# A change to a kernel

A Trainium2 kernel in raw Bass. Each change is traced through the code before it is run; then its result is given, and at the end why.

## The inputs

From the reference program:

~~~python
kernel_name = 'mk_xattn_ffn_d4_seqx_r8_4d8c52'
~~~

The reference program's inputs, by name, type and shape:

~~~text
x: float32 [2, 256, 128]
ctx_1024: float32 [2, 512, 128]
fside_BxS2_0: float32 [2, 512]
L0_xattn_w_out: float32 [128, 128]
L0_xattn_b_out: float32 [128]
L0_ffn_Wg: float32 [128, 8]
L0_ffn_alpha: float32 [8]
L0_ffn_ln_w: float32 [8, 128]
L0_ffn_ln_b: float32 [8, 128]
L0_ffn_fc1_w: float32 [8, 128, 512]
L0_ffn_fc1_b: float32 [8, 512]
L0_ffn_fc2_w: float32 [8, 512, 128]
L0_ffn_fc2_b: float32 [8, 128]
L1_xattn_Wq: float32 [128, 128]
L1_xattn_bq: float32 [128]
L1_xattn_Wk: float32 [128, 128]
L1_xattn_bk: float32 [128]
L1_xattn_Wv: float32 [128, 128]
L1_xattn_bv: float32 [128]
L1_xattn_Wo: float32 [128, 128]
L1_xattn_bo: float32 [128]
L1_ffn_index_b: int32 [256]
L1_ffn_index_t: int32 [256]
L1_ffn_sw1: float32 [64, 128]
L1_ffn_sb1: float32 [64]
L1_ffn_sw2: float32 [64, 128]
L1_ffn_sb2: float32 [64]
L1_ffn_sw3: float32 [128, 64]
L1_ffn_sb3: float32 [128]
L1_ffn_s_ln_g: float32 [64]
L1_ffn_s_ln_b: float32 [64]
L1_ffn_sg_w: float32 [1, 128]
L1_ffn_sg_b: float32 [1]
L1_ffn_eg_w: float32 [8, 128]
L1_ffn_eg_b: float32 [8]
L1_ffn_exp_bias: float32 [8]
L1_ffn_ew1: float32 [8, 64, 128]
L1_ffn_eb1: float32 [8, 64]
L1_ffn_ew2: float32 [8, 64, 128]
L1_ffn_eb2: float32 [8, 64]
L1_ffn_ew3: float32 [8, 128, 64]
L1_ffn_eb3: float32 [8, 128]
L1_ffn_sel_ln_g: float32 [64]
L1_ffn_sel_ln_b: float32 [64]
L2_xattn_Wq: float32 [128, 128]
L2_xattn_Wk: float32 [128, 128]
L2_xattn_Wv: float32 [128, 128]
L2_ffn_clip_x: float32 [1]
L2_ffn_clip_down: float32 [1]
L2_ffn_w_gate: float32 [352, 128]
L2_ffn_w_up: float32 [352, 128]
L2_ffn_w_down: float32 [128, 352]
L3_xattn_Wq: float32 [128, 16, 64]
L3_xattn_bq: float32 [16, 64]
L3_xattn_Wk: float32 [128, 16, 64]
L3_xattn_bk: float32 [16, 64]
L3_xattn_Wv: float32 [128, 16, 64]
L3_xattn_bv: float32 [16, 64]
L3_xattn_Wo: float32 [16, 64, 128]
L3_xattn_bo: float32 [128]
L3_ffn_ln1_w: float32 [128]
L3_ffn_ln2_w: float32 [128]
L3_ffn_wqkv: float32 [192, 128]
L3_ffn_wo: float32 [128, 128]
L3_ffn_gate_w: float32 [8, 128]
L3_ffn_w13: float32 [8, 512, 128]
L3_ffn_w2: float32 [8, 128, 256]
~~~

## The kernel

This version passes the check below. Parts that the changes do not touch are left out, as marked.

~~~python
from contextlib import ExitStack
import numpy as np
import concourse.bass as bass
from concourse import mybir
F32 = mybir.dt.float32
BF16 = mybir.dt.bfloat16
I32 = mybir.dt.int32
U32 = mybir.dt.uint32
ALU = mybir.AluOpType
ACT = mybir.ActivationFunctionType
AX_X = mybir.AxisListType.X
ABSMAX = bass.bass_isa.ReduceOp.absmax
P = 128
NT = 4
T = NT * P
B = 2
SQ = T // B
SK = 512
NK = B * SK
KT = NK // P
H = 16
HD = 8
NPART = 3
PAD = 96
MROW = PAD + 4 * NPART
VW = 32
G = 8
E = 8
F0 = 512
H1 = 64
NU = E + 1
# ... lines 32 to 36 left out
EPS = 1e-5
ROUND = 1.5 * 2.0 ** 23
QMAX = 127.0
NEG = -1e30
CONST = dict(ident=P, mask_n=P, mask_t=P, cos=NT * HD, sin=NT * HD, tokpos=2, eidx=E)
COLS = dict(ln0_w=E, ln0_b=E, fc1_b=E * 4, gcol=5, bq3=8, bk3=8, rms1=1, rms2=1, maskk=KT,
            bsel=5 * NU, fc2_b=P, b9=P)
ROWS = dict(bo0=P, alpha=E, bq1=P, bk1=P, bv1=P, bo1=P, gb=NU, ebias=E, bo3=P,
            clip=2, bv3=1024)
W_A = dict(wo0=P, wg0=E)
W_B = dict(wq1=P, wk1=P, wv1=P, wo1=P)
W_C = dict(w12=NU * P, w3=5 * P)
W_D = dict(wg1=NU, wq2=P, wk2=P, wv2=P, wqkv=192, wo3f=P,
           gate3=E, wo3=8 * P)
def columns(widths):
    at, out = 0, {}
    for name, width in widths.items():
        out[name] = (at, at + width)
        at += width
    return out, at
def mega_kernel(nc, d, out_dram):
    ctx = ExitStack()
    with ctx:
        def sb(name, shape, dt=F32):
            return ctx.enter_context(nc.sbuf_tensor(name, shape, dt))
        def sem(name):
            return ctx.enter_context(nc.semaphore(name))
        def pack(name, widths):
            at, width = columns(widths)
            t = sb(name, [P, width])
            return t, {k: t[:, a:b] for k, (a, b) in at.items()}
# ... lines 68 to 75 left out
        REP = sb("REP", [P, 4 * H * PAD], BF16)
        REPv = REP[:, :].rearrange("p (t h r) -> p t h r", t=4, h=H)
        VX = sb("VX", [P, 8192])
# ... lines 79 to 84 left out
        FC = sb("FC", [P, 8192])
# ... lines 86 to 92 left out
        PR = sb("PR", [P, 8192])
# ... lines 94 to 96 left out
        HH = PR[:, 0:NT * NU * P].rearrange("p (t u n) -> p t u n", t=NT, u=NU)
        U = PR[:, 4608:4608 + NT * 10 * H1].rearrange("p (t u n) -> p t u n", t=NT, u=10)
        SL = FC[:, 0:NT * NU * H1].rearrange("p (t u n) -> p t u n", t=NT, u=NU)
# ... lines 100 to 116 left out
        ZT = PR[:, 0:5 * T].rearrange("p (r t) -> p r t", r=5)
        P2 = PR[:, 0:2048].rearrange("p (t k) -> p t k", t=NT)
        PT2 = PR[:, 2048:4096].rearrange("p (t k q) -> p t k q", t=NT, k=4)
        SG = PR[:, 4096:5632].rearrange("p (c t) -> p c t", c=3)
# ... lines 121 to 129 left out
        OT = scr[:, 3 * T:4 * T]
# ... lines 131 to 134 left out
        ctxT = sb("ctxT", [P, NK])
        CTXN = PR[:, 0:1024].rearrange("p (k n) -> p k n", k=KT)
        identb = sb("identb", [P, P], BF16)
        maskb = sb("maskb", [P, 2, P], BF16)
        onesel = sb("onesel", [P, 4, P], BF16)
# ... lines 140 to 164 left out
        ps = ctx.enter_context(nc.psum_tensor("ps", [P, 8, 512], F32))
        def bank(b, n=1):
            return ps[:, b:b + n, :].rearrange("p b n -> p (b n)")
        def bankb(b):
            return ps[:, b, :].bitcast(BF16)
# ... lines 170 to 187 left out
        S = {n: sem(n) for n in names}
# ... lines 189 to 198 left out
        for n, (_, _, heads) in enumerate(tiles):
# ... lines 200 to 202 left out
        PARTS_TILL = [n for n in range(4) for _ in range(2 if n % 2 else 4)] + [*range(4, 12)] + [12] * 4 \
            + [13] * 4 + [14] * 4
        OLD_TILES = [0, 0, 4, 6] + [10] * 4 + [13, 14, 15, 16] + [20, 24, 24]
        PHASE_TILES = [range(0, 12), range(12, 24), range(24, 32)]
        def stacked(eng, till_tile):
            n = lots_till[till_tile]
            eng.wait_ge(s.stack_dve, (n + 1) // 2)
            eng.wait_ge(s.stack_act, n // 2)
        MAXB = [0, 64, 128, 128 + 24]
        UNIT = [0, 32, 64, 64 + 16]
        TURNS = [1, 2, 3, 4, 5, 7, 9, 10]
        K1 = range(12, 20)
        K1_LOTS = range(24, 40)
        def lot_bank(n):
            return 6 + n % 2 if n in K1_LOTS else 3 + n % 4
        def groups(a, g):
            return a * G + g
        def stack_copy(eng, n, tl, h0, nh):
            kind, t, _ = tiles[tl]
            dst = {"k": Kst, "q": Qst, "Q": Qst, "r": Qst, "4": K4}[kind]
            src = bankb(lot_bank(n))[0:PAD, 0:nh * P].rearrange("p (h t) -> p h t", h=nh)
            to = dst[0:PAD, h0:h0 + nh, t * P:(t + 1) * P]
            return eng.tensor_copy(to, src) if eng is nc.vector else eng.copy(to, src)
# ... lines 226 to 240 left out
            def stack_lots(tile):
                for n, (tl, h0, nh) in enumerate(lots):
                    if tl == tile and n % 2 == odd:
                        eng.wait_ge(s.rep_turned, n + 1)
                        stack_copy(eng, n, tl, h0, nh).then_inc(done, 1)
# ... lines 246 to 252 left out
        SCALES = [float(P) ** -0.5, float(HD) ** -0.5, float(HD) ** -0.5]
        PAIRS3 = H // 2 * 2 * B
        S_BANKS, T_BANKS, O_BANKS = ((0, 1), (2, 3)), (4, 5), (6, 7)
        LAG = 2
        PV3 = 4 + LAG
        def k3_bank(n):
            return 4 + n % 4 if n < 12 else 6 + n % 2
        def v3_bank(n):
            return n % 3 if n < 12 else 6 + n % 2
        def pair3(n):
            g, c, qt = n // 4, n // 2 % 2, n % 2
            b, h0 = group_heads(2, g)
            return g, c, qt, h0 // 2 + c, b
        def group_heads(a, g):
            return g // 4, 4 * (g % 4)
        def add_expert(dve, e, count, b0, y_base=0):
            dve.wait_ge(s.y_ready, y_base + e + 1)
            if count:
                dve.wait_ge(s.y_added, count)
            y = bank(b0 + e % 2).rearrange("p (t n) -> p t n", t=NT)
            for t in range(NT):
                i = dve.scalar_tensor_tensor(out=x[:, t, :], in0=y[:, t, :], scalar=comb[:, t, e:e + 1],
                                             in1=x[:, t, :], op0=ALU.mult, op1=ALU.add)
            i.then_inc(s.y_added, 1)
        @block.sync
        def _(sp):
# ... lines 279 to 282 left out
            sp.dma_start(Kst[PAD:MROW, :, :], d["sel"]).then_inc(s.ld_sel, 16)
            sp.dma_start(onesel[:, :, :], d["onesel"]).then_inc(s.ld_sel, 16)
            sp.dma_start(wa_t[:, :], d["w_a"]).then_inc(s.ld_wa, 16)
            sp.dma_start(cols_t[:, :], d["cols"]).then_inc(s.ld_cols, 16)
            sp.dma_start(ctxT[:, :], d["ctxT"]).then_inc(s.ld_ctxT, 16)
            sp.dma_start(wb_t[:, :], d["w_b"]).then_inc(s.ld_wb, 16)
            sp.dma_start(fc1, d["fc1"]).then_inc(s.ld_fc1, 16)
# ... lines 290 to 309 left out
            def link(ins):
                chain[0] += 1
                ins.then_inc(s.pool_done, 1)
                pool.wait_ge(s.pool_done, chain[0])
# ... lines 314 to 317 left out
            def rstd_of(k):
                pool.wait_ge(s.var_ready, k + 1)
                link(pool.tensor_scalar(ve[:, 0:NT], mv[:, :, 1], EPS, None, ALU.add))
                pool.tensor_tensor(rstd[:, 0:NT], ve[:, 0:NT], nhalf[:, 0:NT], ALU.pow)\
                    .then_inc(s.rstd_ready, 1)
# ... lines 323 to 339 left out
            def bias_values(k):
                pool.wait_ge(s.v3_act, 2 * k + 2)
                link(pool.tensor_tensor(V3[:, k, :], V3[:, k, :], RB["bv3"], ALU.add))
                pool.tensor_scalar(V3[:, k, :], V3[:, k, :], CB["maskk"][:, k:k + 1], None, ALU.mult)\
                    .then_inc(s.v3_biased, 1)
            def quantise(dst, src, inv, tmp):
                link(pool.tensor_scalar(tmp, src, inv, ROUND, ALU.mult, ALU.add))
                link(pool.tensor_scalar(tmp, tmp, -ROUND, QMAX, ALU.add, ALU.min))
                return pool.tensor_scalar(dst, tmp, -QMAX - 1.0, None, ALU.max)
# ... lines 349 to 376 left out
        def _(act):
            def ln_out(k):
                act.wait_ge(s.xn_turned, TURNS.index(k) + 1)
                dst = zT if k == 2 else lnT
                if k in (9, 10):
                    w = CB["rms1"] if k == 9 else CB["rms2"]
                    act.activation(dst[:, :], bank(0), ACT.Copy, scale=w).then_inc(s.lnT_ready, 1)
                else:
                    act.copy(dst[:, :], bank(0)).then_inc(s.lnT_ready, 1)
            def attention(a):
                scale = SCALES[a]
                for step in range(G + 5):
                    g = step - 2
                    n_units = (UNIT[a + 1] - UNIT[a]) // G
                    for part in range(2):
                        if 0 <= g < G:
                            for u in range(part * n_units // 2, (part + 1) * n_units // 2):
                                n = UNIT[a] + g * n_units + u
                                act.wait_ge(s.st_ready, n + 1)
                                if groups(a, g) >= 2:
                                    act.wait_ge(s.pv_ready, groups(a, g) - 1)
                                width = 1024 if a < 2 or u == 0 else 512
                                act.activation(PRg[:, g % 2, u * 1024:u * 1024 + width],
                                               bank(3 + 2 * (n % 2), 2)[:, 0:width], ACT.Exp,
                                               scale=scale).then_inc(s.p_ready, 1)
                        if part == 0 and 0 <= step - 1 < G:
                            m = groups(a, step - 1)
                            gg = step - 1
                            act.wait_ge(s.m_turned, m + 1)
                            b, h0 = group_heads(a, gg)
                            act.copy(Qst[PAD:MROW, h0:h0 + 4, b * SQ:(b + 1) * SQ],
                                     bankb(2)[0:12, 0:SQ].unsqueeze(1).to_broadcast([12, 4, SQ]))\
                               .then_inc(s.mrow_ready, 1)
                    if 0 <= step - 3 < G:
                        m = groups(a, step - 3)
                        act.wait_ge(s.pv_ready, m + 1)
                        if groups(a, step - 3) >= 2:
                            act.wait_ge(s.ot_turned, groups(a, step - 3) - 1)
                        act.copy(OT[:, (m % 2) * SQ:(m % 2 + 1) * SQ], bank(7)[:, (m % 2) * SQ:(m % 2 + 1) * SQ])\
                            .then_inc(s.ot_ready, 1)
            def warm(func):
                act.activation(warmth[:, 1:2], warmth[:, 0:1], func)
            def queries3(r):
                act.wait_ge(s.q3_ready, r + 1)
                act.activation(Q3[:, r, :], bank(O_BANKS[r % 2]), ACT.Identity,
                               bias=bq3s[:, r:r + 1], scale=float(DH3) ** -0.5).then_inc(s.q3_out, 1)
            def attention3():
                for n in range(PAIRS3 + LAG):
                    m = n - LAG
                    for half in range(2):
                        if m >= 0:
                            g, c, qt, _, _ = pair3(m)
                            act.wait_ge(s.t3_ready, 2 * m + half + 1)
                            if m % 4 == 0 and half == 0 and g >= 2:
                                act.wait_ge(s.pv3_ready, g - 1)
                            to = PRg[:, g % 2, (2 * c + half) * 1024:(2 * c + half + 1) * 1024]\
                                .rearrange("p (k q) -> p k q", k=4)
                            act.copy(to[:, :, qt * P:(qt + 1) * P],
                                     bank(T_BANKS[half]).rearrange("p (k q) -> p k q", k=4))\
                                .then_inc(s.pt3_ready, 1)
                        if n < PAIRS3:
                            i = 2 * n + half
                            act.wait_ge(s.nm3_ready, i + 1)
                            if n >= 4:
                                act.wait_ge(s.t3_ready, 2 * (n - 4) + half + 1)
                            act.activation(P3[:, i % 8, :], bank(S_BANKS[n % 2][half]), ACT.Exp,
                                           bias=nm3[:, i % 8:i % 8 + 1],
                                           accum_out=sum3[:, i % 16:i % 16 + 1]).then_inc(s.p3_ready, 1)
                    if n < 6:
                        queries3(n + 2)
            def onat_out(n):
                act.wait_ge(s.onat_turned, n + 1)
                act.copy(OT[:, :], bank(0)).then_inc(s.onatT_ready, 1)
# ... lines 450 to 488 left out
            def values3(n0, n1):
                for n in range(n0, n1):
                    k, half = n // 2, n % 2
                    act.wait_ge(s.v3_ready, n + 1)
                    act.copy(V3[:, k, half * 512:(half + 1) * 512], bank(v3_bank(n))).then_inc(s.v3_act, 1)
# ... lines 494 to 512 left out
            def keys3(n0, n1):
                for n in range(n0, n1):
                    act.wait_ge(s.k3_ready, n + 1)
                    act.activation(K3[:, n // 2, (n % 2) * 512:(n % 2 + 1) * 512], bank(k3_bank(n)),
                                   ACT.Identity, bias=CB["bk3"][:, n // 2:n // 2 + 1]).then_inc(s.k3_act, 1)
# ... lines 518 to 572 left out
        def _(dve):
            chain = [0]
            def link(ins):
                chain[0] += 1
                ins.then_inc(s.dve_done, 1)
                dve.wait_ge(s.dve_done, chain[0])
            told = {}
            def signal(ins, name):
                told[name] = told.get(name, 0) + 1
                ins.then_inc(S[name], 1)
                dve.wait_ge(S[name], told[name])
# ... lines 584 to 600 left out
            def rms_normalise(k):
                for t in range(NT):
                    i = dve.tensor_tensor_reduce(out=rest[:, t * P:(t + 1) * P], in0=x[:, t, :],
                                                 in1=x[:, t, :], scale=1.0 / P, scalar=0.0, op0=ALU.mult,
                                                 op1=ALU.add, accum_out=mv[:, t, 1:2])
                i.then_inc(s.var_ready, 1)
                dve.wait_ge(s.rstd_ready, k + 1)
                for t in range(NT):
                    i = dve.tensor_scalar(xn[:, t, :], x[:, t, :], rstd[:, t:t + 1], None, ALU.mult)
                i.then_inc(s.xn_ready, 1)
            splits = [0]
            def split(src, at, n):
                if OLD_TILES[splits[0]]:
                    dve.wait_ge(s.rep_pool, OLD_TILES[splits[0]])
                    dve.wait_ge(s.rep_act, OLD_TILES[splits[0]])
                splits[0] += 1
                r = rest[:, 0:n]
                signal(dve.tensor_copy(parts[:, 0, at:at + n], src), 'parts_ready')
                link(dve.tensor_tensor(r, src, parts[:, 0, at:at + n], ALU.subtract))
                signal(dve.tensor_copy(parts[:, 1, at:at + n], r), 'parts_ready')
                link(dve.tensor_tensor(r, r, parts[:, 1, at:at + n], ALU.subtract))
                signal(dve.tensor_copy(parts[:, 2, at:at + n], r), 'parts_ready')
# ... lines 623 to 635 left out
            def marked(ins):
                chain[0] += 1
                ins.then_inc(s.dve_done, 1)
                return chain[0]
            def attention(a):
                n_banks = (MAXB[a + 1] - MAXB[a]) // G
                for step in range(G + 4):
                    for part in range(8):
                        if step < G:
                            for u in range(part * n_banks // 8, (part + 1) * n_banks // 8):
                                max_bank(a, step, u)
                        g = step - 4
                        if 0 <= g < G:
                            o = bank(2)[:, 256:512].rearrange("p (t c w) -> p t c w", t=2, c=4)
                            b, h0 = group_heads(a, g)
                            to = Onat[:, 2 * b:2 * b + 2, HD * h0:HD * h0 + 4 * HD].rearrange(
                                "p t (c w) -> p t c w", c=4)
                            if part == 2:
                                dve.wait_ge(s.ot_turned, groups(a, g) + 1)
                                mark = marked(dve.reciprocal(rden[:, :, :].unsqueeze(3), o[:, :, :, HD:HD + 1]))
                            elif part == 3:
                                dve.wait_ge(s.dve_done, mark)
                                dve.tensor_tensor(to, o[:, :, :, 0:HD],
                                                  rden[:, :, :].unsqueeze(3).to_broadcast([P, 2, 4, HD]),
                                                  ALU.mult).then_inc(s.o_ready, 1)
                    if step < G:
                        m = mxs[:, step % 2, :, :]
                        to = mp[:, step % 2, :, :, :]
                        r = mr[:, :].rearrange("p (t h) -> p t h", t=2)
                        dve.wait_ge(s.smax_read, MAXB[a] + (step + 1) * n_banks)
                        if groups(a, step) >= 2:
                            dve.wait_ge(s.m_turned, groups(a, step) - 1)
                        link(dve.tensor_scalar(to[:, :, 0, :], m, -1.0, None, ALU.mult))
                        link(dve.scalar_tensor_tensor(out=r, in0=m, scalar=-1.0, in1=to[:, :, 0, :],
                                                      op0=ALU.mult, op1=ALU.subtract))
                        link(dve.tensor_copy(to[:, :, 1, :], r))
                        dve.tensor_tensor(to[:, :, 2, :], r, to[:, :, 1, :], ALU.subtract)\
                            .then_inc(s.m_ready, 1)
            def attention3():
                def scale_pair(m):
                    dve.wait_ge(s.p3_ready, 2 * m + 2)
                    at = 2 * m % 16
                    mark = marked(dve.reciprocal(rsum3[:, at % 8:at % 8 + 2], sum3[:, at:at + 2]))
                    dve.wait_ge(s.dve_done, mark)
                    for half in range(2):
                        i = (2 * m + half) % 8
                        dve.tensor_scalar(P3[:, i, :], P3[:, i, :], rsum3[:, i:i + 1], None, ALU.mult)\
                            .then_inc(s.scaled3_ready, 1)
                def out3(g):
                    dve.wait_ge(s.pv3_ready, g + 1)
                    dve.tensor_copy(OT3b[g // 4][:, 2 * (g % 4):2 * (g % 4) + 2, :],
                                    bank(O_BANKS[g % 2]).rearrange("p (r q) -> p r q", r=2))\
                        .then_inc(s.o3_ready, 1)
                for n in range(PAIRS3 + PV3 + 4):
                    if n < PAIRS3:
                        for half in range(2):
                            i = 2 * n + half
                            dve.wait_ge(s.s3_ready, i + 1)
                            if n >= 4:
                                dve.wait_ge(s.p3_ready, i - 7)
                            dve.tensor_reduce(nm3[:, i % 8:i % 8 + 1], bank(S_BANKS[n % 2][half]), AX_X, ALU.max,
                                              negate=True).then_inc(s.nm3_ready, 1)
                    if 0 <= n - 1 < PAIRS3:
                        scale_pair(n - 1)
                    g, part = divmod(n - PV3 - 4, 4)
                    if 0 <= g < G and part == 0:
                        out3(g)
            def project(n, last=True):
                dve.wait_ge(s.proj_ready, n + 1)
                i = dve.tensor_tensor(x[:, :, :], x[:, :, :],
                                      bank(1).rearrange("p (t n) -> p t n", t=NT), ALU.add)
                signal(i, 'x_ready') if last else link(i)
            def add_row(row):
                link(dve.tensor_tensor(x[:, :, :], x[:, :, :],
                                       RB[row].unsqueeze(1).to_broadcast([P, NT, P]), ALU.add))
            def one_hots(n_hot):
                link(dve.tensor_copy(i8f[:, :, :], i8[:, :, :]))
                for j in range(n_hot):
                    i = dve.tensor_tensor(oh[:, j, :, :], C["eidx"].unsqueeze(1).to_broadcast([P, NT, E]),
                                          i8f[:, :, j:j + 1].to_broadcast([P, NT, E]), ALU.is_equal)
                link(i)
            def top8(src):
                for t in range(NT):
                    i = dve.max(v8[:, t, :], src[:, t, 0:E])
                link(i)
                for t in range(NT):
                    i = dve.max_index(i8[:, t, :], v8[:, t, :], src[:, t, 0:E])
                link(i)
            def mix(j0, j1):
                for j, w in ((0, j0), (1, j1)):
                    i = dve.tensor_tensor(oh[:, j, :, :], oh[:, j, :, :],
                                          gt[:, :, w:w + 1].to_broadcast([P, NT, E]), ALU.mult)
                link(i)
                link(dve.tensor_tensor(comb[:, :, 0:E], oh[:, 0, :, :], oh[:, 1, :, :], ALU.add))
# ... lines 730 to 732 left out
            dve.wait_ge(s.ld_const, 16)
            dve.tensor_copy(identb[:, :], C["ident"]).then_inc(s.setup_dve, 1)
            dve.tensor_copy(maskb[:, 0, :], C["mask_n"]).then_inc(s.setup_dve, 1)
            dve.tensor_copy(maskb[:, 1, :], C["mask_t"]).then_inc(s.setup_dve, 1)
            xn_f = xn[:, :, :].rearrange("p t n -> p (t n)")
            for b in range(B):
                dve.wait_ge(s.ld_ctx, 16)
                split(CTXN[:, 4 * b:4 * b + 4, :].rearrange("p k n -> p (k n)"), 0, SK)
                spread_and_stack(dve, range(6 * b, 6 * b + 2), range(0))
                if b == 0:
# ... lines 743 to 745 left out
                spread_and_stack(dve, range(6 * b + 2, 6 * b + 4), range(6 * b, 6 * b + 2))
                split(xn_f[:, b * SQ:(b + 1) * SQ], SK, SQ)
                spread_and_stack(dve, range(6 * b + 4, 6 * b + 6), range(6 * b + 2, 6 * b + 6))
            dve.wait_ge(s.ld_rows, 16)
# ... lines 750 to 785 left out
            def hidden_input(e):
                if e >= 2:
                    dve.wait_ge(s.h_ready, 4 * (e - 1))
                dve.tensor_scalar(hdT[:, e % 2, :], zT[:, :], CB["ln0_w"][:, e:e + 1],
                                  CB["ln0_b"][:, e:e + 1], ALU.mult, ALU.add).then_inc(s.hd_ready, 1)
            def keys_values(t):
                dve.wait_ge(s.kv1_ready, t + 1)
                kv = bank(6)
                dve.tensor_tensor(Vaug[:, t, :, 0:HD], kv[:, P:2 * P].rearrange("p (h c) -> p h c", h=H),
                                  RB["bv1"].rearrange("p (h c) -> p h c", h=H), ALU.add)
                signal(dve.tensor_tensor(Onat[:, t % 4, :], kv[:, 0:P], RB["bk1"], ALU.add), 'kv1_read')
                split(Onat[:, t % 4, :], P * (t % 4), P)
                spread_and_stack(dve, [K1[t]], [])
# ... lines 799 to 843 left out
            def hidden(t):
                dve.wait_ge(s.u_ready, t + 1)
                dve.tensor_tensor(HH[:, t, :, :].rearrange("p u n -> p (u n)"),
                                  bank(3 * (t % 2), 3)[:, 0:NU * P], b12, ALU.add)\
                    .then_inc(s.hh_ready, 1)
# ... lines 849 to 930 left out
            def quantise(dst, src, inv, tmp):
                link(dve.tensor_scalar(tmp, src, inv, ROUND, ALU.mult, ALU.add))
                link(dve.tensor_scalar(tmp, tmp, -ROUND, QMAX, ALU.add, ALU.min))
                return dve.tensor_scalar(dst, tmp, -QMAX - 1.0, None, ALU.max)
# ... lines 935 to 1051 left out
        def _(pe):
            ident = C["ident"]
            def turn_xn(k):
                pe.wait_ge(s.xn_ready, k + 1)
                for t in range(NT):
                    i = pe.transpose(bank(0)[:, t * P:(t + 1) * P], xn[:, t, :], ident)
                i.then_inc(s.xn_turned, 1)
            def stack(tile_range):
                for n, (tl, h0, nh) in enumerate(lots):
                    if tl not in tile_range:
                        continue
                    for spread_by in (s.rep_dve, s.rep_act, s.rep_pool):
                        pe.wait_ge(spread_by, tl + 1)
                    if n >= 4:
                        back = 2 if n in K1_LOTS else 4
                        pe.wait_ge(s.stack_act if n % 2 else s.stack_dve, (n - back) // 2 + 1)
                    for h in range(nh):
                        i = pe.transpose(bankb(lot_bank(n))[0:PAD, h * P:(h + 1) * P],
                                         REPv[:, tl % 4, h0 + h, :], identb[:, :])
                    i.then_inc(s.rep_turned, 1)
            def scores_max(a, g, part):
                b, h0 = group_heads(a, g)
                n_banks = (MAXB[a + 1] - MAXB[a]) // G
                for u in range(part * n_banks // 4, (part + 1) * n_banks // 4):
                    n = MAXB[a] + g * n_banks + u
                    if n >= 2:
                        pe.wait_ge(s.smax_read, n - 1)
                    if a < 2:
                        q0, h = b * SQ + (u // 4) * P, h0 + u % 4
                        i = pe.matmul(bank(n % 2), Qst[0:PAD, h, q0:q0 + P], Kst[0:PAD, h, b * SK:(b + 1) * SK],
                                      start=True, stop=True)
                    elif u == 0:
                        for c in range(4):
                            o = bank(n % 2)[:, c * P:(c + 1) * P]
                            pe.matmul(o, Qst[0:PAD, h0 + c, b * SQ:b * SQ + P], K4[0:PAD, h0 // 4, b * SQ:b * SQ + P],
                                      start=True, stop=False)
                            i = pe.matmul(o, identb[:, :], maskb[:, 0, :], start=False, stop=True)
                    else:
                        for c in range(2):
                            h = h0 + 2 * (u - 1) + c
                            o = bank(n % 2)[:, c * SQ:(c + 1) * SQ]
                            pe.matmul(o, Qst[0:PAD, h, b * SQ + P:(b + 1) * SQ], K4[0:PAD, h0 // 4, b * SQ:(b + 1) * SQ],
                                      start=True, stop=False)
                            i = pe.matmul(o[:, P:SQ], identb[:, :], maskb[:, 0, :], start=False, stop=True)
                    i.then_inc(s.smax_ready, 1)
            def scores_exp(a, g, part):
                b, h0 = group_heads(a, g)
                n_units = (UNIT[a + 1] - UNIT[a]) // G
                pe.wait_ge(s.mrow_ready, groups(a, g) + 1)
                for u in range(part * n_units // 4, (part + 1) * n_units // 4):
                    n = UNIT[a] + g * n_units + u
                    if n >= 2:
                        pe.wait_ge(s.p_ready, n - 1)
                    o = bank(3 + 2 * (n % 2), 2)
                    if a < 2:
                        h = h0 + u
                        for k in range(4):
                            k0 = b * SK + k * P
                            ok = o[:, k * SQ:(k + 1) * SQ]
                            i = pe.matmul(ok, Kst[0:MROW, h, k0:k0 + P], Qst[0:MROW, h, b * SQ:(b + 1) * SQ],
                                          start=True, stop=True)
                    elif u == 0:
                        for c in range(0, 4, 2):
                            ok = o[:, c * SQ:(c + 2) * SQ].rearrange("p (c q) -> p c q", c=2)
                            pe.matmul(ok, K4[0:PAD, h0 // 4, b * SQ:b * SQ + P],
                                      Qst[0:PAD, h0 + c:h0 + c + 2, b * SQ:(b + 1) * SQ], start=True, stop=False)
                            for j in range(2):
                                pe.matmul(ok[:, j, :], onesel[0:MROW, c + j, :],
                                          Qst[0:MROW, h0 + c + j, b * SQ:(b + 1) * SQ], start=False, stop=False)
                            i = pe.matmul(ok[:, :, 0:P], identb[:, :],
                                          maskb[:, 1, :].unsqueeze(1).to_broadcast([P, 2, P]),
                                          start=False, stop=True)
                    else:
                        ok = o[:, 0:512].rearrange("p (c q) -> p c q", c=4)
                        pe.matmul(ok, K4[0:PAD, h0 // 4, b * SQ + P:(b + 1) * SQ],
                                  Qst[0:PAD, h0:h0 + 4, b * SQ + P:(b + 1) * SQ], start=True, stop=False)
                        for j in range(4):
                            pe.matmul(ok[:, j, :], onesel[0:MROW, j, :],
                                      Qst[0:MROW, h0 + j, b * SQ + P:(b + 1) * SQ], start=False, stop=False)
                        i = pe.matmul(ok, identb[:, :], maskb[:, 1, :].unsqueeze(1).to_broadcast([P, 4, P]),
                                      start=False, stop=True)
                    i.then_inc(s.st_ready, 1)
            def turn_max(a, g):
                n = groups(a, g)
                pe.wait_ge(s.m_ready, n + 1)
                if n >= 1:
                    pe.wait_ge(s.mrow_ready, n)
                back = g - 3
                if n and (back >= 0 or g == 0):
                    pe.wait_ge(s.o_ready, a * G + back + 1 if g else a * G)
                for t in range(2):
                    i = pe.transpose(bankb(2)[0:12, t * P:(t + 1) * P],
                                     mp[:, g % 2, t, :, :].rearrange("p i h -> p (i h)"), identb[:, :])
                i.then_inc(s.m_turned, 1)
            def probs_values(a, g, chunks):
# ... lines 1147 to 1151 left out
                pr = PRg[:, g % 2, :]
                if n >= 1 and chunks[0] == 0:
                    pe.wait_ge(s.ot_ready, n)
                o = bank(7)[:, (n % 2) * SQ:(n % 2 + 1) * SQ]
# ... lines 1156 to 1159 left out
                    for c in range(4 if chunks[-1] == 3 else 0):
                        i = pe.matmul(o[32 * c:32 * c + VW, P:SQ], V4[:, 2 * b + 1, h0 // 4, :],
                                      pr[:, 1024 + c * P:1024 + (c + 1) * P], start=False, stop=True)
                else:
                    for k in chunks:
                        for c in range(4):
                            i = pe.matmul(o[32 * c:32 * c + VW, :], Vaug[:, 4 * b + k, h0 + c, :],
                                          pr[:, c * 1024 + k * SQ:c * 1024 + (k + 1) * SQ],
                                          start=(k == 0), stop=(k == 3))
                if chunks[-1] == 3:
                    i.then_inc(s.pv_ready, 1)
            def turn_out(a, g):
                n = groups(a, g)
                pe.wait_ge(s.ot_ready, n + 1)
                pe.wait_ge(s.mrow_ready, min(groups(a, g) + 3, (a + 1) * G))
                if g:
                    pe.wait_ge(s.o_ready, groups(a, g))
                m = groups(a, g) % 2
                for t in range(2):
                    i = pe.transpose(bank(2)[:, 256 + t * P:256 + (t + 1) * P],
                                     OT[:, m * SQ + t * P:m * SQ + (t + 1) * P], ident)
                i.then_inc(s.ot_turned, 1)
            def attention(a):
                for step in range(G + 4):
                    for part in range(4):
                        if step < G:
                            scores_max(a, step, part)
                        if 0 <= step - 2 < G:
                            scores_exp(a, step - 2, part)
                        if part == 0 and 0 <= step - 4 < G:
                            turn_out(a, step - 4)
                        if part == 2 and 0 <= step - 1 < G:
                            turn_max(a, step - 1)
                        if part and 0 <= step - 3 < G:
                            probs_values(a, step - 3, ([], [0], [1], [2, 3])[part])
            def queries3(r):
                if r >= 2:
                    pe.wait_ge(s.q3_out, r - 1)
                pe.matmul(bank(O_BANKS[r % 2]), W3[:, 0, r * P:(r + 1) * P], lnT[:, :], start=True, stop=True)\
                    .then_inc(s.q3_ready, 1)
            def attention3():
                def scores_pair(n):
                    _, _, qt, r, b = pair3(n)
                    if n >= 2:
                        pe.wait_ge(s.p3_ready, 2 * (n - 2) + 2)
                    if n < PAIRS3 // 2:
                        pe.wait_ge(s.q3_out, r + 1)
                    q0 = b * SQ + qt * P
                    for half in range(2):
                        d0 = DH3 * half
                        pe.matmul(bank(S_BANKS[n % 2][half]), Q3[d0:d0 + DH3, r, q0:q0 + P],
                                  K3[d0:d0 + DH3, r, b * SK:(b + 1) * SK], start=True, stop=True)\
                            .then_inc(s.s3_ready, 1)
                def turn_pair(m):
                    for half in range(2):
                        i = 2 * m + half
                        pe.wait_ge(s.scaled3_ready, i + 1)
                        if m >= 1:
                            pe.wait_ge(s.pt3_ready, i - 1)
                        for k in range(4):
                            ins = pe.transpose(bank(T_BANKS[half])[:, k * P:(k + 1) * P],
                                               P3[:, i % 8, k * P:(k + 1) * P], ident)
                        ins.then_inc(s.t3_ready, 1)
                def values_part(g, part):
                    b, h0 = group_heads(2, g)
                    if part == 0:
                        pe.wait_ge(s.pt3_ready, 8 * (g + 1))
                        pe.wait_ge(s.v3_biased, 4 * (b + 1))
                        pe.wait_ge(s.q3_out, 8)
                        if g >= 2:
                            pe.wait_ge(s.o3_ready, g - 1)
                    pr = PRg[:, g % 2, :]
                    r = part // 2
                    for k in (2 * (part % 2), 2 * (part % 2) + 1):
                        for c in range(2):
                            pv = pe.matmul(bank(O_BANKS[g % 2])[DH3 * c:DH3 * (c + 1), r * SQ:(r + 1) * SQ],
                                           V3[:, 4 * b + k, DH3 * (h0 + 2 * r + c):DH3 * (h0 + 2 * r + c + 1)],
                                           pr[:, (2 * r + c) * 1024 + k * SQ:(2 * r + c) * 1024 + (k + 1) * SQ],
                                           start=(k == 0), stop=(k == 3))
                    if part == 3:
                        pv.then_inc(s.pv3_ready, 1)
                for n in range(PV3 + 4 * G):
                    if n < PAIRS3:
                        scores_pair(n)
                    if n < 6:
                        queries3(n + 2)
                    if 0 <= n - LAG < PAIRS3:
                        turn_pair(n - LAG)
                    if n >= PV3 and (n - PV3) % 2:
                        values_part(*divmod(n - PV3 - 1, 4))
                        values_part(*divmod(n - PV3, 4))
            def project(n, a, w):
                pe.wait_ge(s.o_ready, (a + 1) * G)
                for t in range(NT):
                    i = pe.transpose(bank(0)[:, t * P:(t + 1) * P], Onat[:, t, :], ident)
                i.then_inc(s.onat_turned, 1)
                pe.wait_ge(s.onatT_ready, min(n, 2) + 1)
                for t in range(NT):
                    i = pe.matmul(bank(1)[:, t * P:(t + 1) * P], OT[:, t * P:(t + 1) * P], w, start=True, stop=True)
                i.then_inc(s.proj_ready, 1)
            def project3():
                for t in range(NT):
                    pe.wait_ge(s.o3_ready, G // 2 if t < 2 else G)
                    for r in range(8):
                        i = pe.matmul(bank(1)[:, t * P:(t + 1) * P],
                                      OT3b[t // 2][:, r, (t % 2) * P:(t % 2 + 1) * P],
                                      WD["wo3"][:, r * P:(r + 1) * P], start=(r == 0), stop=(r == 7))
                i.then_inc(s.proj_ready, 1)
            def values3(n0, n1):
                for n in range(n0, n1):
                    if n >= 3:
                        pe.wait_ge(s.v3_act, n - 2 if n < 14 else n - 1)
                    pe.matmul(bank(v3_bank(n)), ctxT[:, (n // 2) * P:(n // 2 + 1) * P],
                              W3[:, 2, (n % 2) * 512:(n % 2 + 1) * 512], start=True, stop=True)\
                        .then_inc(s.v3_ready, 1)
            pe.wait_ge(s.setup_dve, 4)
            stack(PHASE_TILES[0])
            stacked(pe, PHASE_TILES[0][-1])
            pe.wait_ge(s.ld_sel, 32)
            attention(0)
            pe.wait_ge(s.ld_wa, 16)
            project(0, 0, WA["wo0"])
            turn_xn(1)
            pe.wait_ge(s.lnT_ready, 1)
            for t in range(NT):
                i = pe.matmul(bank(2)[:, t * E:(t + 1) * E], lnT[:, t * P:(t + 1) * P], WA["wg0"],
                              start=True, stop=True)
            i.then_inc(s.logit_ready, 1)
            turn_xn(2)
            pe.wait_ge(s.ld_cols, 16)
            pe.wait_ge(s.ld_fc1, 16)
            pe.wait_ge(s.ld_fc2, 16)
            pe.wait_ge(s.lnT_ready, 2)
            def expert_up(e):
                pe.wait_ge(s.hd_ready, e + 1)
                for c in range(4):
                    if e:
                        pe.wait_ge(s.act_ready, 4 * (e - 1) + c + 1)
                    pe.matmul(bank(c), fc1[:, e, c * P:(c + 1) * P], hdT[:, e % 2, :], start=True, stop=True)\
                        .then_inc(s.h_ready, 1)
            def expert_down(e):
                pe.wait_ge(s.act_ready, 4 * e + 4)
                if e >= 2:
                    pe.wait_ge(s.y_added, e - 1)
                for t in range(NT):
                    for c in range(4):
                        i = pe.matmul(bank(4 + e % 2)[:, t * P:(t + 1) * P], actT[:, e % 2, c, t * P:(t + 1) * P],
                                      fc2[:, e, c, :], start=(c == 0), stop=(c == 3))
                i.then_inc(s.y_ready, 1)
            pe.wait_ge(s.ld_wb, 16)
            pe.wait_ge(s.ld_ctxT, 16)
            def keys_values(t):
                if t >= 2:
                    pe.wait_ge(s.stack_dve, lots_till[K1[t - 2]] // 2)
                if t:
                    pe.wait_ge(s.kv1_read, t)
                pe.matmul(bank(6)[:, 0:P], ctxT[:, t * P:(t + 1) * P], WB["wk1"], start=True, stop=True)
                pe.matmul(bank(6)[:, P:2 * P], ctxT[:, t * P:(t + 1) * P], WB["wv1"],
                          start=True, stop=True).then_inc(s.kv1_ready, 1)
            expert_up(0)
            for e in range(E):
                if e == 1:
                    pe.wait_ge(s.comb_ready, 1)
                    for t in range(NT):
                        i = pe.transpose(bank(7)[0:E, t * P:(t + 1) * P], comb[:, t, 0:E], ident)
                    i.then_inc(s.comb_turned, 1)
                if e + 1 < E:
                    expert_up(e + 1)
                keys_values(e)
                expert_down(e)
                if e:
                    pe.wait_ge(s.combT_ready, 1)
                    pe.wait_ge(s.kv1_read, e + 1)
                    stack(K1[e - 1:e])
            for t in range(NT):
                i = pe.matmul(bank(3)[:, t * P:(t + 1) * P], combT[0:E, t * P:(t + 1) * P],
                              CB["fc2_b"][0:E, :], start=True, stop=True)
            i.then_inc(s.y_ready, 1)
            stack(K1[E - 1:E])
            turn_xn(3)
            pe.wait_ge(s.lnT_ready, 3)
            for t in range(NT):
                i = pe.matmul(bank(2)[:, t * P:(t + 1) * P], lnT[:, t * P:(t + 1) * P], WB["wq1"],
                              start=True, stop=True)
            i.then_inc(s.q2_ready, 1)
            stack(PHASE_TILES[1][8:12])
            stacked(pe, PHASE_TILES[1][-1])
            attention(1)
            project(1, 1, WB["wo1"])
            turn_xn(4)
            pe.wait_ge(s.lnT_ready, 4)
            pe.wait_ge(s.ld_wd, 16)
            pe.wait_ge(s.ld_w12, 16)
            pe.wait_ge(s.ld_w3s, 16)
            for t in range(NT):
                i = pe.matmul(bank(7)[:, t * NU:(t + 1) * NU], lnT[:, t * P:(t + 1) * P], WD["wg1"],
                              start=True, stop=True)
            i.then_inc(s.logit_ready, 1)
            for t in range(NT):
                if t >= 2:
                    pe.wait_ge(s.hh_ready, t - 1)
                for c in range(3):
                    w = min(512, NU * P - 512 * c)
                    i = pe.matmul(bank(3 * (t % 2) + c)[:, 0:w], lnT[:, t * P:(t + 1) * P],
                                  w12[:, 512 * c:512 * c + w], start=True, stop=True)
                i.then_inc(s.u_ready, 1)
            pe.wait_ge(s.comb_ready, 2)
            for t in range(NT):
                i = pe.transpose(bank(6)[0:NU, t * P:(t + 1) * P], comb[:, t, :], ident)
            i.then_inc(s.comb_turned, 1)
            for r in range(5):
                i = pe.matmul(bank(7)[0:NU, 0:P], CB["bsel"][:, r * NU:(r + 1) * NU], w3s[:, r, :],
                              start=(r == 0), stop=(r == 4))
            i.then_inc(s.b9_ready, 1)
            pe.wait_ge(s.ld_w3, 16)
            pe.wait_ge(s.hh_ready, 3)
            values3(0, 12)
            pe.wait_ge(s.combT_ready, 2)
            pe.wait_ge(s.b9_read, 1)
            for n in range(2):
                pe.matmul(bank(6 + n), WD["wk2"], ctxT[:, n * 512:(n + 1) * 512], start=True, stop=True)\
                    .then_inc(s.kv2_ready, 1)
            for n in range(2):
                pe.wait_ge(s.kv2_read, n + 1)
                for k in range(4):
                    i = pe.matmul(bank(6 + n)[:, k * P:(k + 1) * P], ctxT[:, (4 * n + k) * P:(4 * n + k + 1) * P],
                                  WD["wv2"], start=True, stop=True)
                i.then_inc(s.kv2_ready, 1)
# ... lines 1388 to 1390 left out
            for r in range(5):
                for t in range(NT):
                    i = pe.transpose(bank(r)[:, t * P:(t + 1) * P],
                                     U[:, t, 2 * r:2 * r + 2, :].rearrange("p u n -> p (u n)"), ident)
                i.then_inc(s.z_turned, 1)
            pe.wait_ge(s.zT_dve, 3)
# ... lines 1397 to 1405 left out
            def keys3(n0, n1):
                for n in range(n0, n1):
                    if n >= 4:
                        pe.wait_ge(s.k3_act, n - 3 if n < 14 else n - 1)
                    r, half = n // 2, n % 2
                    pe.matmul(bank(k3_bank(n)), W3[:, 1, r * P:(r + 1) * P], ctxT[:, half * 512:(half + 1) * 512],
                              start=True, stop=True).then_inc(s.k3_ready, 1)
            keys3(0, 1)
# ... lines 1414 to 1420 left out
            for t in range(NT):
                pe.matmul(bank(t), rest[:, t * P:(t + 1) * P], KT2[:, (t // 2) * SK:(t // 2 + 1) * SK],
                          start=True, stop=True).then_inc(s.s2_ready, 1)
            def turn_probs(t):
                pe.wait_ge(s.p2_ready, t + 1)
                for k in range(4):
                    i = pe.transpose(bank(4 + t)[:, k * P:(k + 1) * P], P2[:, t, k * P:(k + 1) * P], ident)
                i.then_inc(s.p2_turned, 1)
            def times_values(t):
                pe.wait_ge(s.pt2_ready, t + 1)
                for k in range(4):
                    i = pe.matmul(bank(0)[:, t * P:(t + 1) * P], PT2[:, t, k, :], V2[:, 4 * (t // 2) + k, :],
                                  start=(k == 0), stop=(k == 3))
                return i
# ... lines 1435 to 1443 left out
            for m in range(2):
                for c in range(3):
                    i = pe.transpose(bankb(1 + m)[:, c * P:(c + 1) * P], wq2i[:, m, c, :], identb[:, :])
                i.then_inc(s.wq_turned, 1)
            for c in range(3):
                n = P if c < 2 else I2R
                i = pe.transpose(bankb(3)[0:n, c * P:(c + 1) * P], wd2i[:, c * P:c * P + n], identb[:, :])
            i.then_inc(s.wq_turned, 1)
            keys3(8, 12)
            pe.wait_ge(s.xq_ready, 1)
            for t in range(NT):
                i = pe.transpose(bankb(0)[:, t * P:(t + 1) * P], xqi[:, t, :], identb[:, :])
            i.then_inc(s.xq_turned, 1)
            pe.wait_ge(s.xqT_ready, 1)
            pe.wait_ge(s.wq_read, 3)
            pe.wait_ge(s.k3_act, 12)
            for c in range(3):
                n = P if c < 2 else I2R
                for m in range(2):
                    pe.matmul(bank(3 * m + c)[0:n, :], wgT[:, m, c, 0:n], xqT[:, :], start=True, stop=True)\
                        .then_inc(s.g2_ready, 1)
            keys3(12, 16)
            pe.wait_ge(s.k3_act, 16)
            pe.wait_ge(s.hq_ready, 1)
            for c in range(3):
                n = P if c < 2 else I2R
                i = pe.matmul(bank(6), wdT[0:n, c, :], hqT[0:n, c, :], start=(c == 0), stop=(c == 2))
            i.then_inc(s.y2_ready, 1)
            pe.wait_ge(s.y2_read, 1)
            for t in range(NT):
                i = pe.transpose(bank(7)[:, t * P:(t + 1) * P], rest[:, t * P:(t + 1) * P], ident)
            i.then_inc(s.y2_turned, 1)
            values3(12, 13)
            pe.wait_ge(s.x_ready, 6)
            values3(13, 16)
            turn_xn(7)
            pe.wait_ge(s.lnT_ready, 6)
            pe.wait_ge(s.v3_act, 16)
            queries3(0)
            queries3(1)
            attention3()
            project3()
            turn_xn(9)
            pe.wait_ge(s.lnT_ready, 7)
            for pair in range(2):
                for j in range(2):
                    t = 2 * pair + j
                    i = pe.matmul(bank(1 + pair)[:, 192 * j:192 * (j + 1)], lnT[:, t * P:(t + 1) * P],
                                  WD["wqkv"], start=True, stop=True)
                i.then_inc(s.qkv_ready, 1)
            stack(PHASE_TILES[2])
            stacked(pe, PHASE_TILES[2][-1])
            attention(2)
            project(3, 2, WD["wo3f"])
            turn_xn(10)
            pe.wait_ge(s.lnT_ready, 8)
            pe.wait_ge(s.ld_w13, 16)
            pe.wait_ge(s.ld_w2e, 16)
            def up3(e):
                for c in range(4):
                    if e:
                        if c < 2:
                            pe.wait_ge(s.act_ready, 4 * E + 2 * (e - 1) + c + 1)
                        else:
                            pe.wait_ge(s.hd_ready, E + 2 * (e - 1) + c - 1)
                    pe.matmul(bank(c), w13[:, e, c * P:(c + 1) * P], lnT[:, :], start=True, stop=True)\
                        .then_inc(s.h_ready, 1)
            def down3(e):
                pe.wait_ge(s.hd_ready, E + 2 * e + 2)
                if e >= 2:
                    pe.wait_ge(s.y_added, E + e - 1)
                for t in range(NT):
                    for c in range(2):
                        i = pe.matmul(bank(4 + e % 2)[:, t * P:(t + 1) * P], actT[:, e % 2, c, t * P:(t + 1) * P],
                                      w2e[:, e, c, :], start=(c == 0), stop=(c == 1))
                i.then_inc(s.y_ready, 1)
            up3(0)
            for t in range(NT):
                i = pe.matmul(bank(6)[:, t * E:(t + 1) * E], lnT[:, t * P:(t + 1) * P], WD["gate3"],
                              start=True, stop=True)
            i.then_inc(s.logit_ready, 1)
            for e in range(E):
# ... lines 1526 to 1528 left out
def kernel(**inputs):
# ... lines 1530 to 1534 left out
    def pack(widths, parts):
        return np.ascontiguousarray(np.concatenate([np.reshape(parts[k], (P, w)) for k, w in widths.items()], 1))
    def chunks(w):
        return np.moveaxis(w.reshape(*w.shape[:-1], -1, P), -1, 0)
    def row(v):
        return np.broadcast_to(v.reshape(1, -1), (P, v.size))
    def on_top(v):
        return np.concatenate([v, np.zeros((P - v.shape[0], v.shape[1]), v.dtype)], 0)
# ... lines 1543 to 1547 left out
    const = pack(CONST, dict(
        ident=np.eye(P, dtype=f32), mask_n=np.where(i[None, :] > i[:, None], f32(NEG), f32(0)),
        mask_t=np.where(i[:, None] > i[None, :], f32(NEG), f32(0)), cos=np.cos(angle), sin=np.sin(angle) * sign,
        tokpos=np.stack([i, i + P], 1).astype(f32), eidx=row(np.arange(E, dtype=f32))))
    sel = np.zeros((4 * NPART, H, NK), bfloat16)
    onesel = np.zeros((P, 4, P), bfloat16)
    for c in range(4):
        sel[c::4, c::4] = 1
        onesel[PAD + c:MROW:4, c] = 1
    g, lb = a["L1_ffn_sel_ln_g"], a["L1_ffn_sel_ln_b"]
    gcol = np.stack([np.concatenate([g, g])] * 4 + [np.concatenate([a["L1_ffn_s_ln_g"], np.ones(H1, f32)])], 1)
# ... lines 1559 to 1577 left out
    def rows_of_three(w):
        return np.concatenate([w, np.ones((3 * P - I2, P), f32)], 0).reshape(3, P, P).transpose(1, 0, 2)
    arrays = {
        "const": const, "cols": cols, "rows": rows, "sel": sel, "onesel": onesel,
        "x": a["x"].reshape(NT, P, P).transpose(1, 0, 2),
        "ctx": a["ctx_1024"].reshape(KT, P, P).transpose(1, 0, 2),
        "ctxT": a["ctx_1024"].reshape(NK, P).T,
        "w_a": pack(W_A, dict(wo0=a["L0_xattn_w_out"].T, wg0=a["L0_ffn_Wg"])),
        "w_b": pack(W_B, dict(wq1=a["L1_xattn_Wq"], wk1=a["L1_xattn_Wk"], wv1=a["L1_xattn_Wv"],
# ... lines 1587 to 1606 left out
    dram = {k: nc.dram_tensor(f"in_{k}", v.shape, mybir.dt.from_np(v.dtype), kind="ExternalInput").ap()
            for k, v in arrays.items()}
    out = nc.dram_tensor("out", (P, NT, P), F32, kind="ExternalOutput").ap()
# ... lines 1610 to 1614 left out
~~~

## The check

Each version is built for the chip and then run in the instruction-level simulator with its race detector on. The run must end, and the outputs must be finite and agree with the reference within bounds. A version can fail by a data race, a semaphore race, a deadlock, NaN or inf, wrong values, a read of memory that it has not written, or a refusal by the build. The simulator fills memory that was never written with NaN and refuses most reads of bytes that still belong to an earlier tile.

## Change 1, to the kernel above

~~~diff
--- before.py
+++ after.py
@@ -1184,6 +1184,9 @@
                     for part in range(4):
                         if step < G:
                             scores_max(a, step, part)
+                        if a < 2 and step < 2:
+                            for _ in range(3):
+                                pe.matmul(bank(6), identb[:, :], onesel[:, :, :], start=True, stop=True)
                         if 0 <= step - 2 < G:
                             scores_exp(a, step - 2, part)
                         if part == 0 and 0 <= step - 4 < G:
@@ -1272,6 +1275,9 @@
                     pe.matmul(bank(v3_bank(n)), ctxT[:, (n // 2) * P:(n // 2 + 1) * P],
                               W3[:, 2, (n % 2) * 512:(n % 2 + 1) * 512], start=True, stop=True)\
                         .then_inc(s.v3_ready, 1)
+            def keep_busy(n, b):
+                for _ in range(n):
+                    pe.matmul(bank(b), ident, ctxT[:, 0:SK], start=True, stop=True)
             pe.wait_ge(s.setup_dve, 4)
             stack(PHASE_TILES[0])
             stacked(pe, PHASE_TILES[0][-1])
@@ -1279,6 +1285,8 @@
             attention(0)
             pe.wait_ge(s.ld_wa, 16)
             project(0, 0, WA["wo0"])
+            pe.wait_ge(s.ld_ctxT, 16)
+            keep_busy(4, 5)
             turn_xn(1)
             pe.wait_ge(s.lnT_ready, 1)
             for t in range(NT):
@@ -1286,6 +1294,7 @@
                               start=True, stop=True)
             i.then_inc(s.logit_ready, 1)
             turn_xn(2)
+            keep_busy(2, 5)
             pe.wait_ge(s.ld_cols, 16)
             pe.wait_ge(s.ld_fc1, 16)
             pe.wait_ge(s.ld_fc2, 16)
@@ -1336,16 +1345,19 @@
                               CB["fc2_b"][0:E, :], start=True, stop=True)
             i.then_inc(s.y_ready, 1)
             stack(K1[E - 1:E])
+            keep_busy(3, 7)
             turn_xn(3)
             pe.wait_ge(s.lnT_ready, 3)
             for t in range(NT):
                 i = pe.matmul(bank(2)[:, t * P:(t + 1) * P], lnT[:, t * P:(t + 1) * P], WB["wq1"],
                               start=True, stop=True)
             i.then_inc(s.q2_ready, 1)
+            keep_busy(3, 7)
             stack(PHASE_TILES[1][8:12])
             stacked(pe, PHASE_TILES[1][-1])
             attention(1)
             project(1, 1, WB["wo1"])
+            keep_busy(4, 5)
             turn_xn(4)
             pe.wait_ge(s.lnT_ready, 4)
             pe.wait_ge(s.ld_wd, 16)
@@ -1483,6 +1495,7 @@
             queries3(1)
             attention3()
             project3()
+            keep_busy(9, 5)
             turn_xn(9)
             pe.wait_ge(s.lnT_ready, 7)
             for pair in range(2):
@@ -1491,10 +1504,12 @@
                     i = pe.matmul(bank(1 + pair)[:, 192 * j:192 * (j + 1)], lnT[:, t * P:(t + 1) * P],
                                   WD["wqkv"], start=True, stop=True)
                 i.then_inc(s.qkv_ready, 1)
+            keep_busy(3, 7)
             stack(PHASE_TILES[2])
             stacked(pe, PHASE_TILES[2][-1])
             attention(2)
             project(3, 2, WD["wo3f"])
+            keep_busy(4, 5)
             turn_xn(10)
             pe.wait_ge(s.lnT_ready, 8)
             pe.wait_ge(s.ld_w13, 16)
~~~

### Trace

1. The diff, hunk by hunk.
- Hunk 1, PE `attention(a)`: for a < 2 and step < 2, three bf16 matmuls per part of `identb` by `onesel[:, :, :]` into `bank(6)`, with no semaphore.
- Hunk 2: defines `keep_busy(n, b)`, n fp32 matmuls of `ident` by `ctxT[:, 0:SK]` into bank b, with no wait and no increment.
- Hunk 3, after `project(0, 0, ...)`: wait `ld_ctxT` 16, then `keep_busy(4, 5)`.
- Hunk 4, after `turn_xn(2)`: `keep_busy(2, 5)`.
- Hunk 5, after `stack(K1[E - 1:E])`: `keep_busy(3, 7)`. After the wq1 matmuls: `keep_busy(3, 7)`. After `project(1, 1, ...)`: `keep_busy(4, 5)`.
- Hunk 6, after `project3()`: `keep_busy(9, 5)`.
- Hunk 7, after the wqkv matmuls: `keep_busy(3, 7)`. After `project(3, 2, ...)`: `keep_busy(4, 5)`.

2. Operands of hunk 1. `identb` is written by DVE and PE waits for `setup_dve` 4 first. `onesel` is bf16 [P, 4, P], loaded whole on `ld_sel`, and `pe.wait_ge(s.ld_sel, 32)` stands before `attention(0)`. The output is [128, 512] fp32, 2 KiB, one bank; the moving operand has 4 * 128 = 512 columns. The output is 2-D and the moving operand 3-D with equal element counts. Whether the builder compares ranks is not shown by any printed line, so no fault can rest on it.

3. Bank 6 in `attention`, steps 0 and 1. `scores_max` uses banks 0 and 1, `turn_max` uses bank 2, and `scores_exp` uses `bank(3 + 2 * (n % 2), 2)` but only from step 2. `probs_values` uses bank 7. Earlier readers of bank 6 are the lot copies of DVE and ACT. `stacked(pe, PHASE_TILES[0][-1])` and `stacked(pe, PHASE_TILES[1][-1])` wait for all of these before each call. At step 2, unit 1 overwrites bank 6 with start=True from the same engine, and matmuls complete in program order. This place is clean.

4. Operands of `keep_busy`. Is `ctxT` loaded before the first call? `pe.wait_ge(s.ld_ctxT, 16)` is added just ahead of it. `ctxT` is its own SBUF tensor of NK = 1024 columns, so 0:512 is in bounds. `ident` comes from `ld_const`, which DVE waited for before raising `setup_dve`. Both are fp32, K = 128, M = 128, N = 512: legal.

5. Bank 5 after `project(0, ...)`. Last unit of attention 0 is n = 63, odd, banks 5 and 6, read by ACT's Exp. ACT's `OT` copy for group 7 comes at step 10, after the Exps of step 9, and ScalarE is strict FIFO; it raises `ot_ready` to 8. `turn_out` waits for that, and `project` waits `o_ready` 8. The read is over. The same holds for a = 1 and for a = 2 (last unit 79, also odd).

6. Bank 5 in hunk 4. The next user is `expert_down(1)` at `bank(4 + e % 2)`, again PE. DVE reads it only after `y_ready`. No other engine touches bank 5 in between in the printed lines.

7. Hunk 5, first call, bank 7. Which lots does `stack(K1[E - 1:E])` write? K1 = range(12, 20), so K1[7] is tile 19. K1_LOTS = range(24, 40) covers 8 tiles, two lots each: tile 12 has 24 and 25, tile 15 has 30 and 31, tile 19 has 38 and 39. `lot_bank(n)` gives `6 + n % 2`: lot 38 in bank 6, lot 39 in bank 7.

8. Who reads lot 39, and has it finished? The readers are in `stack_lots`: `if tl == tile and n % 2 == odd`, `eng.wait_ge(s.rep_turned, n + 1)`, then `stack_copy(...).then_inc(done, 1)`. `stacked` counts `(n + 1) // 2` for `stack_dve` and `n // 2` for `stack_act`, so odd lots belong to ACT. ACT may begin to read `bankb(7)[0:96, 0:1024]` once `rep_turned` is 40, and raises `stack_act` to 20 at the end.

9. What does PE wait for between writing lot 39 and `keep_busy(3, 7)`? Inside `stack`, before lot 39, back = 2 and the wait is `stack_act` >= (39 - 2) // 2 + 1 = 19, which covers lot 37 only. After the eight transposes come `i.then_inc(s.rep_turned, 1)` and then at once `pe.matmul(bank(7), ident, ctxT[:, 0:SK], ...)`, three times, over all 128 partitions and the full 2 KiB. No wait on `stack_act` 20 stands between. The first later wait that covers it is in `stacked(pe, PHASE_TILES[1][-1])` or a later transitive one, all after the writes.

10. Can the omitted lines order it? For ACT's read to come first, the wait would have to be on PE between the `rep_turned` increment and the matmul. Those PE lines are printed in full and contain none. ACT cannot have read earlier, since it needs `rep_turned` = 40, which the last transpose itself raises. So nothing makes the PE write wait for ACT's read of bank 7, on any schedule. The Trainium skill's page on PSUM says that a TensorE write and a ScalarE read in the same bank and quadrant at once raise a collision, and that the guard must be by bank. If the matmul lands first, `Kst` for the second eight heads of tile 19 also takes ctxT values.

11. Remaining calls. Second `keep_busy(3, 7)`: it follows the `lnT_ready` 3 wait; whether ACT's lot 39 copy precedes `ln_out(3)` is in left-out lines and is not settled. The next stacks use banks 3 to 6. Hunk 6: bank 5 is T_BANKS[1], read by ACT; `values_part(7, 0)` waits `pt3_ready` 64, so the reads are done. Hunk 7, bank 7: it is O_BANKS[1], read by DVE in `out3`, and `project3` waits `o3_ready` 8. These last two are clean.

12. Weighing. The one certain fault is the first `keep_busy(3, 7)`: a PE write of PSUM bank 7 against ACT's copy of lot 39, with nothing between them. Wrong keys could follow from the same overlap, but the detector reports the unordered pair first. The forecast is a data race.

Verdict before the run: it fails with a data race (chance of passing: 4 in 100).

### Result

The version failed with a data race.

~~~text
PsumBankConflict: PSUM bank conflict (core 0): Activation READ(ps) and the earlier PE WRITE(ps) both use PSUM bank 7, partitions 0-31, and nothing orders them: the earlier instruction is PE instruction #907 and engine Activation is only synchronized with PE instructions through #906.
Prior Instruction I-4814 :  PE Matmult out=[dt.float32@ps_set+3584:[[4096, 128], [1, 512]]] in=[dt.float32@ctxT_set:[[1024, 128], [1, 512]], dt.float32@const_t_set:[[458, 128], [1, 128]]] start_tensor_calc=True stop_tensor_calc=True tile_size=(128, 128) tile_position=(0, 0) 
Current Instruction I-631 : ACT TensorCopy wait:S[rep_turned]>=40 out=[dt.bfloat16@Kst_set+9088:[[16384, 96], [1024, 8], [1, 128]]] in=[dt.bfloat16@ps_set+7168:[[8192, 96], [1, 1024]]]  update:S[stack_act]++1
~~~

## Trying a fix

Steps 7 to 10 found this. PE #907 is the first `keep_busy(3, 7)` matmul; Activation, waiting `rep_turned` 40, copies lot 39, synchronized only through #906. Bank 1 is free there, since `expert_down(7)` waited `act_ready` 32. The second call, unsettled in step 11, moves too.

~~~diff
--- before.py
+++ after.py
@@ -1346,5 +1346,5 @@
             i.then_inc(s.y_ready, 1)
             stack(K1[E - 1:E])
-            keep_busy(3, 7)
+            keep_busy(3, 1)
             turn_xn(3)
             pe.wait_ge(s.lnT_ready, 3)
@@ -1353,5 +1353,5 @@
                               start=True, stop=True)
             i.then_inc(s.q2_ready, 1)
-            keep_busy(3, 7)
+            keep_busy(3, 1)
             stack(PHASE_TILES[1][8:12])
             stacked(pe, PHASE_TILES[1][-1])
~~~

Bank 1's last contents, from `expert_up(7)`, are consumed before `act_ready` reaches 32, and PE writes nothing there again until `attention(1)`, whose `scores_max` starts fresh. Lot 39 keeps bank 7 to itself. No count or space total changes. The remaining risk is a later `keep_busy` call that the first failure hid, or a left-out reader; the calls into banks 5 and 7 look ordered by `ot_ready`, `pt3_ready` and `o3_ready`, so a pass is expected. Chance of passing: 90 in 100.

The patched version passed the check.

The run confirms that no race is reported once both calls write bank 1; it was not run on a chip. The patch cures the fault, adds no wait and keeps the fillers. "PE writes nothing there again until `attention(1)`" is false: the second `keep_busy(3, 1)` does, in PE order. The reads of bank 1 that raise `act_ready` are in left-out lines; `expert_up`, which waits for that semaphore before it reuses a bank, fits them. That this second call needed moving is not proven, since no run tested it alone.

## Why change 1 failed

The rule comes from the message and from the Trainium skill's page on PSUM: a TensorE write and a ScalarE read of one bank and quadrant must be ordered.

Before the change, PE's next write of bank 7 was in `probs_values` of `attention(1)`, behind the waits of `stacked(pe, PHASE_TILES[1][-1])`, so ACT's copy had ended.

A chip could be harmed: where the two accesses overlap, the skill page gives a collision error with wrong data read, and a matmul that lands before the copy replaces the lot.

The trace in hindsight. The forecast was right, and steps 7 to 10 decided it. Three side statements are false. Step 3, "Earlier readers of bank 6 are the lot copies": before `attention(1)` DVE also reads it in `keys_values`, closed by `kv1_read` 8. Step 5, "Last unit of attention 0 is n = 63": `UNIT[1]` is 32, so it is 31, also odd; 63 belongs to attention 1. Step 9 puts the first later covering wait in `stacked` or after: lot 43 in `stack(PHASE_TILES[1][8:12])` already waits for `stack_act` 20. Step 7's two lots per tile rested on left-out lines; the message's 40 and eight heads fit it. Step 11's doubt about the second bank 7 call stays open; the patched version moves that call.

To carry over. When filler matmuls are added right after a PE phase that hands PSUM banks to another engine, check for the chosen bank that PE has waited for the last reader's increment, or for one that is ordered after it, not only for the one that the phase itself needed for reuse.
